# A change to a kernel

A Trainium2 kernel in raw Bass. Each change is traced through the code before it is run; then its result is given, and at the end why.

## The inputs

From the reference program:

~~~python
kernel_name = 'mk_conv_attn_hybrid_d2_conv_nchw384_r2_3d1904'
~~~

The reference program's inputs, by name, type and shape:

~~~text
x: float32 [16, 192, 32, 32]
L0_conv_ln_g: float32 [192, 32, 32]
L0_conv_ln_b: float32 [192, 32, 32]
L0_conv_wq_p: float32 [8, 24, 24]
L0_conv_bq_p: float32 [8, 24]
L0_conv_wq_d: float32 [192, 1, 3, 3]
L0_conv_bq_d: float32 [192]
L0_conv_wk_p: float32 [8, 24, 24]
L0_conv_bk_p: float32 [8, 24]
L0_conv_wk_d: float32 [192, 1, 3, 3]
L0_conv_bk_d: float32 [192]
L0_conv_wv_p: float32 [8, 24, 24]
L0_conv_bv_p: float32 [8, 24]
L0_conv_wv_d: float32 [192, 1, 3, 3]
L0_conv_bv_d: float32 [192]
L0_conv_alpha: float32 [8]
L0_conv_w_f: float32 [192, 192]
L0_conv_b_f: float32 [192]
L1_attn_W_qkv: float32 [576, 192]
L1_attn_W_proj: float32 [192, 192]
L1_attn_b_proj: float32 [192]
L1_ffn_gate_w: float32 [192, 4]
L1_ffn_gate_b: float32 [4]
L1_ffn_w1: float32 [4, 192, 768]
L1_ffn_b1: float32 [4, 768]
L1_ffn_w2: float32 [4, 768, 192]
L1_ffn_b2: float32 [4, 192]
~~~

## The kernel

This version passes the check below. Parts that the changes do not touch are left out, as marked.

~~~python
from contextlib import ExitStack
import concourse.bass as bass
from concourse import mybir
F32 = mybir.dt.float32
F32R = mybir.dt.float32r
BF16 = mybir.dt.bfloat16
I32 = mybir.dt.int32
U32 = mybir.dt.uint32
ALU = mybir.AluOpType
ACT = mybir.ActivationFunctionType
AX = mybir.AxisListType.X
NEG = -3.0e38
P = 128
BANK = 512
def hybrid_block_kernel(nc, x, ln_g, ln_b, conv_w, conv_bias_row, conv_taps, conv_bias, alpha_rows, w_f_t, b_f,
                        w_qkv_a, w_qkv_b, w_proj, w_proj_t, b_proj, gate_w_a, gate_w_b, gate_b, w1_a, w1_b, b1_t,
                        w2, b2, out):
    B, C, SH, SW = x.shape
    N = SH * SW
    NC = N // P
# ... lines 21 to 31 left out
    H, D = 6, C // 6
    PAIR_GROUPS = 3
    SCALE = float(D) ** -0.5
# ... lines 35 to 37 left out
    CB = C - P
    CE = C + E
    QC = N // BANK
    TPC = BANK // P
    PAIRS = NH // 2
    W = 32
    ROUNDS = [(kind, n) for f in range(2) for kind, n in (("pair", 2 * f), ("pair", 2 * f + 1), ("values", f))]
    NR = len(ROUNDS)
    assert (N, C, CB, QC, HC * NH) == (1024, 192, 64, 2, C) and KROWS[0] <= P
    NBLK = 2 * B * N // BANK + E - 1
    OPENED = 2 * N // BANK
# ... lines 49 to 52 left out
    EARLY = 5
    FRONT = EARLY + E
    FRONT_COL = NBLK + 1
# ... lines 56 to 64 stand in the diff
        place = [0]
        def at(name, shape, dt, offset):
            return nc.alloc_sbuf_tensor_at(name, shape, dt, offset=base + offset)
# ... lines 68 to 72 left out
        def sb(name, shape, dt=F32):
            t = at(name, shape, dt, place[0])
            place[0] += size(shape, dt)
            return t
        def sb_split(name, shape):
            hi = sb(name + "_hi", shape, F32R)
            src = at(name + "_src", shape, F32, place[0])
# ... lines 80 to 85 left out
        x_sb = at("x_sb", [HALF, 2, N], F32, 2 * (PAIRS - 1) * RING)
        lng = at("lng", [HALF, 2, N], F32, 2 * PAIRS * RING)
        lnb = at("lnb", [HALF, 2, N], F32, 2 * PAIRS * RING + 4 * 2 * N)
        assert 2 * PAIRS * RING + 2 * 4 * 2 * N <= place[0]
# ... lines 90 to 95 stand in the diff
        TAB = U + size([P, E, BL], F32)
        tab = at("tab", [1, TABLE], I32, TAB)
        assert TAB + size([1, TABLE], I32) <= place[0]
        wqa_hi, wqa_lo, wqa_src = sb_split("wqkv_a", [P, 3 * C])
        wqb_hi, wqb_lo, wqb_src = sb_split("wqkv_b", [P, 3 * C])
        wf_t = sb("wf_t", [2 * W, PAIRS, CE])
# ... lines 102 to 114 left out
        block_mask = sb("block_mask", [P, 2 * W])
        ones_avg = sb("ones_avg", [HALF, HALF])
        earlier = sb("earlier", [P, P])
        ones128 = sb("ones128", [P, P])
        before = sb("before", [P, E, E])
        before_k = sb("before_k", [P, NC, NC])
        opens = sb("opens", [P, NBLK // 2])
        minus_half = sb("minus_half", [P, 8])
        pstat = sb("pstat", [HALF, 4, 6])
        pmv = sb("pmv", [HALF, 2])
        img = sb("img", [HALF, 8])
        lm = sb("lm", [P, 2, 2 * W])
        mix = sb("mix", [P, 2, CE])
        sm = sb("sm", [P, 8])
# ... lines 129 to 131 left out
        tmv2 = sb("tmv2", [P, NC, 2])
        rstd2 = sb("rstd2", [P, 2, NC])
# ... lines 134 to 141 left out
        t_sb = sb("t_sb", [P, NC, CE])
        xn = at("xn", [HALF, 2, N], F32, place[0])
        v_sb = at("v_sb", [P, NC, C], F32, place[0])
        norm_sb = at("norm_sb", [P, 2 * P], F32, place[0] + 4 * NC * C)
        aT = at("aT", [P, 2 * P], F32, place[0] + 4 * NC * C + 4 * 2 * P)
        place[0] += 4 * 2 * N
        book_at = place[0]
# ... lines 149 to 159 left out
        is_open, at_place = book("is_open", [FRONT, E]), book("at_place", [FRONT, FRONT])
        front_key, front_rank = book("front_key", [FRONT]), book("front_rank", [FRONT])
        front = book("front", [2 * FRONT])
        assert booked[0] <= place[0]
        R_T = place[0]
        T0 = sb("T0_hi", [P, N], F32R)
        T1 = sb("T1", [P, N], F32R)
        T2 = sb("T2_lo", [P, N], F32R)
        NP = 3
        p_sb = [at(f"p_sb{n}", [P, N], F32, R_T + 4096 * n) for n in range(NP)]
        R = place[0]
        K = 1024
# ... lines 172 to 178 stand in the diff
            routed_at[0] += size([P] + shape, F32)
            return t
        gs, gx, gate, chosen, rank = (rt(name, [NC, E]) for name in "gs gx gate chosen rank".split())
        gcmp, geq = rt("gcmp", [NC, E, E]), rt("geq", [NC, E, E])
        ahead_of = at("ahead_of", [P, NC, E, NC], F32, routed_at[0] - 2 * 4 * NC * E * E)
        gsum, rowsum = rt("gsum", [NC, 4]), rt("rowsum", [E])
# ... lines 185 to 191 stand in the diff
        QKl = at("QKl", [P, 3, N], F32R, R + 60 * K)
        vp = at("vp", [P, 2, N], F32, R + 54 * K)
        PT = [at(f"PT{h}", [P, NC, P], F32, R + (48 + 4 * h) * K) for h in range(H)]
        A_END = R + 72 * K
        assert base + A_END <= nc.sbuf_usable_end, (base + A_END, nc.sbuf_usable_end)
        wp_src = [at(f"wp_src{i}", [P, C], F32, R + 65 * K + 768 * i) for i in range(4)]
        bp_src = at("bp_src", [P, 2], F32, R + 69 * K)
        bp_row = at("bp_row", [P, 2, P], F32, R + 70 * K)
        bpb = at("bpb", [P, C], F32, R + 71 * K)
        wtap = [at(f"wtap{s}", [P, NH, CM], F32, R + 54 * K + 3 * K * s) for s in range(2)]
        mask_wide = at("mask_wide", [P, P], F32, R + 68 * K)
# ... lines 203 to 220 stand in the diff
        g_lo = sb("g_lo", [P, 2, BANK], F32R)
        y_sb2 = [sb(f"y_rows{n}", [P, TPC, C]) for n in range(2)]
        got = [sb(f"got{n}", [P, TPC, 2, C]) for n in range(2)]
# ... lines 224 to 226 left out
        assert base + place[0] <= nc.sbuf_usable_end, (base + place[0], nc.sbuf_usable_end)
        cur_early = at("cur_early", [P, 4 * W1L], F32R, place[0] - 2 * 4 * (BANK + BANK))
        assert place[0] - 2 * 4 * (BANK + BANK) + 4 * 4 * W1L <= A_END
        ctx.enter_context(nc.sbuf_tensor("whole_map", [P, max(A_END, place[0]) // 4], F32))
        ps = ctx.enter_context(nc.psum_tensor("ps", [P, 8 * BANK], F32))
        def bank(b, n=1):
            return ps[:, b * BANK:(b + n) * BANK]
        def sem(name):
            return ctx.enter_context(nc.semaphore(name))
        def sems(text):
            return map(sem, text.split())
        conv_ps, qkT_ps, logit_ps, attnT_ps, mix_ps, y_ps = sems("conv_ps qkT_ps logit_ps attnT_ps mix_ps y_ps")
        lnT_ps, qk_ps, v_ps, s_ps, pT_ps, pv_ps, norm_ps, o_ps, stat_ps, count_ps = sems(
            "lnT_ps qk_ps v_ps s_ps pT_ps pv_ps norm_ps o_ps stat_ps count_ps")
        conv_sb, e_sb, mix_sb, T_hi, qk_hi, v_done, exp_sb, PT_act, norm_cp, gexp_sb = sems(
            "conv_sb e_sb mix_sb T_hi qk_hi v_done exp_sb PT_act norm_cp gexp_sb")
        chain, qkT_sb, qkT_sb2, lm_sb, attn_sb, attnT_sb, y_sb, veps, xhat_sb, T_lo, qk_lo, mx_sb, PT_dve, linv_sb, at_sb, o_sb = sems(
            "chain qkT_sb qkT_sb2 lm_sb attn_sb attnT_sb y_sb veps xhat_sb T_lo qk_lo mx_sb PT_dve linv_sb at_sb o_sb")
        xtwice_sb = sem("xtwice_sb")
        veps2, xhat2_sb, gsub, rowsum_sb, count_sb, slot_sb, table_sb = sems(
            "veps2 xhat2_sb gsub rowsum_sb count_sb slot_sb table_sb")
        xstat, img_veps, xg_sb, xn_sb, xn_flat, wide_sb, rstd_sb, rstd2_sb, tb_sb, img_rstd = sems(
            "xstat img_veps xg_sb xn_sb xn_flat wide_sb rstd_sb rstd2_sb tb_sb img_rstd")
        ring_ld = [sem(f"ring_ld{p}") for p in range(PAIRS)]
        WAVES = [(0, 2 * P), (2 * P, BANK), (BANK, N)]
        key_ld = [[sem(f"key_ld{w}_{j}") for j in range(2)] for w in range(3)]
        query_ld = [[sem(f"query_ld{w}_{j}") for j in range(2)] for w in range(3)]
        x_ld, t_st, sent, cleared, dram_written = sems("x_ld t_st sent cleared dram_written")
        scr_w = [sem(f"scr_w{h}") for h in range(2)]
        w_ld = {k: sem("w_ld_" + k) for k in "conv small proj qkv ln mask gate zero w1a w1b w2 bias".split()}
# ... lines 257 to 268 stand in the diff
        got_ld = [sem(f"got_ld{n}") for n in range(2)]
        tt_ld = [sem(f"tt_ld{n}") for n in range(2)]
        out_st = [sem(f"out_st{n}") for n in range(2)]
        block = ctx.enter_context(nc.Block())
        def rows_of(i):
            return xhat2_at[i + 1 == B]
# ... lines 275 to 282 left out
        def last_opened(i):
            return min(OPENED * (i + 1) + E - 1, NBLK) - 1
# ... lines 285 to 299 left out
        def clear_blocks(sp, i):
            for r in range(last_opened(i - 1) + 1 if i else 0, last_opened(i) + 1):
                sp.dma_start(routed[BANK * r:BANK * (r + 1), :], zero_rows[:, :]).then_inc(cleared, 16)
# ... lines 303 to 306 left out
        def load_queries(queue, w, j, r, part):
            cols, half = slice(*WAVES[w]), WAVES[w][0] // BANK
            inside_half = slice(WAVES[w][0] - BANK * half, WAVES[w][1] - BANK * half)
            queue.dma_start(QS[D * r:D * (r + 1), half, j:H:2, inside_half].bitcast(F32),
# ... lines 311 to 337 left out
        def newly_scored():
            ahead, with_unit, n = [0, 1, 2], [], 3
            for m in range(NU):
                mine = []
                while n < NU and n <= m + (2 if wide_unit(n) else 3):
                    mine.append(n)
                    n += 1
                with_unit.append(mine)
# ... lines 346 to 348 left out
        class Passage:
# ... lines 350 to 362 left out
            def done(self, n, eng):
# ... lines 364 to 386 left out
        UNITS = [(i, c) for i in range(B) for c in range(QC)]
        def finish_block(u):
            i, c = UNITS[u]
            return max(OPENED * (i + 1) + E - 1, FRONT) + 2 + c
# ... lines 391 to 394 left out
        UNIT_OF = {finish_block(u): u for u in range(len(UNITS))}
# ... lines 396 to 402 left out
        LATE = 7
        LATE_USES = []
# ... lines 405 to 413 left out
        def _(sp):
# ... lines 415 to 442 left out
            sp.dma_start(zero_rows.rearrange("(p k) c -> p (k c)", k=TPC), zeros[:, :]).then_inc(w_ld["zero"], 16)
            sp.wait_ge(w_ld["zero"], 16)
            clear_blocks(sp, 0)
            for i in range(B):
                if i:
                    sp.wait_ge(o_sb, NC * i)
                    sp.dma_start(tokens[i - 1], t_sb[:, :, 0:C]).then_inc(t_st, 16)
# ... lines 450 to 469 left out
                if i:
                    sp.wait_ge(sent, SENT * i)
# ... lines 472 to 489 left out
            def block_rows_of(what, r):
                if r >= FRONT:
                    return what[BANK * r:BANK * (r + 1), :]
                col = FRONT_COL + FRONT + r
                row = sp.value_load(tab[0:1, col:col + 1], min_val=0, max_val=BANK * (FRONT - 1))
                return what[bass.ds(row, BANK), :]
            def load_weights(r):
# ... lines 497 to 499 left out
                sp.dma_start(weights_of(r)[:, :].bitcast(F32), w_all[:, bass.ds(expert, 1), 0:4 * W1L].rearrange("p e f -> p (e f)").bitcast(F32)
                             ).then_inc(cur_ld[r % 2], 16)
# ... lines 502 to 521 stand in the diff
                sp.wait_ge(outs_sb, 2 * u + 1)
                sp.dma_start(o_img[0:P, :], outs_a[u % 2][:, :]).then_inc(out_st[u % 2], 16)
                sp.wait_ge(outs_sb, 2 * u + 2)
                sp.dma_start(o_img[P:C, :], outs_b[u % 2][:, :]).then_inc(out_st[u % 2], 16)
            sp.wait_ge(front_sb, 1)
            sp.wait_ge(sent, SENT * (B - 1))
# ... lines 528 to 535 left out
            sp.wait_ge(o_sb, NC * B)
            sp.dma_start(tokens[B - 1], t_sb[:, :, 0:C]).then_inc(t_st, 16)
            for r in range(NBLK):
# ... lines 539 to 567 stand in the diff
            g.memset(wconv[0][:, :, :], 0.0)
            g.memset(wconv[1][:, :, :], 0.0)
            g.memset(wtap[0][:, :, :], 0.0)
# ... lines 571 to 582 left out
            g.memset(zeros[:, :], 0.0)
# ... lines 584 to 589 left out
            g.memset(ident_bf[:, :], 0.0)
            g.memset(held[:, :], 0.0)
            g.memset(nblk[:, :, :], 0.0)
# ... lines 593 to 598 stand in the diff
                g.affine_select(out=m[:, :], in_=m[:, :], compare_op=ALU.not_equal, fill=1.0, base=0,
                                pattern=[[-1, P]], channel_multiplier=1)
            g.affine_select(out=keep_q[:, :], in_=keep_q[:, :], compare_op=ALU.is_ge, fill=NEG, base=0,
                            pattern=[[-1, P]], channel_multiplier=1)
            g.affine_select(out=earlier[:, :], in_=earlier[:, :], compare_op=ALU.is_ge, fill=0.0, base=-1,
                            pattern=[[1, P]], channel_multiplier=-1)
            g.affine_select(out=before[:, :, :], in_=before[:, :, :], compare_op=ALU.is_ge, fill=1.0, base=0,
                            pattern=[[-1, E], [1, E]], channel_multiplier=0)
            g.affine_select(out=before_k[:, :, :], in_=before_k[:, :, :], compare_op=ALU.is_ge, fill=1.0, base=0,
                            pattern=[[-1, NC], [1, NC]], channel_multiplier=0)
            bm = mask_wide[:, :].rearrange("p (h c) -> p h c", c=W)
            g.affine_select(out=bm, in_=bm, compare_op=ALU.is_ge, fill=NEG, base=0,
                            pattern=[[-W, P // W], [0, W]], channel_multiplier=1).then_inc(setup_pool, 1)
            pool.wait_ge(setup_pool, 6)
            g.affine_select(out=bm, in_=bm, compare_op=ALU.is_ge, fill=NEG, base=W - 1,
                            pattern=[[W, P // W], [0, W]], channel_multiplier=-1).then_inc(mask_rows, 1)
            pool.wait_ge(mask_rows, 1)
            g.affine_select(out=bm, in_=bm, compare_op=ALU.is_ge, fill=NEG, base=HC - 1,
                            pattern=[[0, P // W], [-1, W]], channel_multiplier=0).then_inc(setup_pool, 1)
            pool.wait_ge(setup_pool, 7)
            pool.wait_ge(img_rstd, 1)
            g.iota(order_r[TP, :], [[1, NBLK]], base=0, channel_multiplier=0, allow_small_or_imprecise_dtypes=True)
            g.memset(d_expert[TP, 1:E], 1.0)
            g.memset(d_expert[TP, 0:1], float(1 - E))
            g.memset(tab_f[TP, :], float(E - 1)).then_inc(setup_pool, 1)
            pool.wait_ge(setup_pool, 8)
            def token_rstd(i, j):
                pool.wait_ge(veps, 2 * i + j + 1)
                ch = slice(TPC * j, TPC * (j + 1))
                g.tensor_tensor(rstd[:, 1, ch], rstd[:, 0, ch], minus_half[:, 0:TPC], ALU.pow).then_inc(rstd_sb, 1)
            def token_rstd2(i, j):
                pool.wait_ge(veps2, 2 * i + j + 1)
                ch = slice(TPC * j, TPC * (j + 1))
                g.tensor_tensor(rstd2[:, 1, ch], rstd2[:, 0, ch], minus_half[:, 0:TPC], ALU.pow).then_inc(rstd2_sb, 1)
# ... lines 633 to 640 left out
            def split_weights(hi, lo, src, last=False):
                g.tensor_copy(hi, src).then_inc(w_hi, 1)
                halves[0] += 1
                pool.wait_ge(w_hi, halves[0])
# ... lines 645 to 654 left out
            def split_behind(qc):
# ... lines 656 to 665 left out
                    split_first(1, 1)
                    split_second(1)
                if qc in (5, 6):
# ... lines 669 to 684 stand in the diff
                g.tensor_tensor(t_sb[:, ch, :], t_sb[:, ch, :],
                                b2p_bc[:, :].unsqueeze(1).to_broadcast([P, TPC, CE]), ALU.add).then_inc(tb_sb, 1)
# ... lines 687 to 699 stand in the diff
                    load_queries(g, 0, j, 2, QKh)
                pool.wait_ge(qk_lo, NQ * i + PAIR_GROUPS)
# ... lines 702 to 708 stand in the diff
                    if qc == 0:
                        output_bias(i, 1)
                    if qc == 2 and i + 1 < B:
# ... lines 712 to 718 left out
            def copy_biases(r):
                expert = pool.value_load(tab[0:1, expert_col(r):expert_col(r) + 1], min_val=0, max_val=E - 1)
                if r >= 2:
# ... lines 722 to 761 stand in the diff
            links = [0]
            def link(ins):
                links[0] += 1
                ins.then_inc(chain, 1)
                dve.wait_ge(chain, links[0])
# ... lines 767 to 774 left out
            def deviation(i, at_bank):
# ... lines 776 to 779 left out
                link(v.tensor_tensor(img[:, 2:3], img[:, 1:2], img[:, 1:2], ALU.mult))
# ... lines 781 to 784 left out
            def gain(i, h):
                if i == 0 and h == 0:
                    dve.wait_ge(w_ld["ln"], 32)
                v.scalar_tensor_tensor(out=x_sb[:, h, :], in0=x_sb[:, h, :], scalar=img[:, 0:1],
                                       in1=lng[:, h, :], op0=ALU.subtract, op1=ALU.mult).then_inc(xg_sb, 1)
            def shift(i, h):
# ... lines 791 to 797 left out
                rows = lambda a: a.rearrange("p (a b) -> p a b", b=SW)
                v.scalar_tensor_tensor(out=interior(h), in0=rows(x_sb[:, h, :]), scalar=img[:, 5:6],
                                       in1=rows(lnb[:, h, :]), op0=ALU.mult, op1=ALU.add).then_inc(xn_sb, 1)
# ... lines 801 to 812 left out
            v.tensor_tensor(block_mask[:, :], mask_wide[:, 0:2 * W], mask_wide[:, 2 * W:P], ALU.max)
            v.tensor_copy(ident_r[:, :], ident[:, :]).then_inc(setup_dve, 1)
            dve.wait_ge(w_ld["conv"], 16 * (2 * len(TAPS) + 4))
            for s in range(2):
                ins = v.tensor_tensor(wconv[s][:, :, 0:CM], wconv[s][:, :, 0:CM], wtap[s][:, :, :], ALU.mult)
            ins.then_inc(setup_dve, 1)
            dve.wait_ge(w_ld["proj"], 16 * 7)
            for k, rows in enumerate((P, CB)):
                v.tensor_copy(bp_row[0:rows, k, :], bp_src[0:rows, k:k + 1].to_broadcast([rows, P])
# ... lines 822 to 827 left out
            def split_qkv(hi, lo, src):
                dve.wait_ge(w_ld["qkv"], 32)
                queries = src[:, 0:2 * C].rearrange("p (f r) -> p f r", r=P)[:, :, 0:2 * D]
                link(v.tensor_scalar(queries, queries, SCALE, None, ALU.mult))
                link(v.tensor_copy(hi[:, :], src[:, :]))
                link(v.tensor_tensor(lo[:, :], src[:, :], hi[:, :].bitcast(F32), ALU.subtract))
            def gate_columns(of, rows):
                link(v.tensor_tensor(gtmp[0:rows, :, :], of[:, 0:C].unsqueeze(1).to_broadcast([rows, E, C]),
                                     gw_bc[0:rows, :, :].rearrange("p c e -> p e c"), ALU.mult))
                link(v.tensor_reduce(of[:, C:CE], gtmp[0:rows, :, :], AX, ALU.add))
            def finish_setup(step):
                if step == 0:
# ... lines 840 to 843 left out
                    gate_columns(wf_t[:, 0, :], 2 * W)
# ... lines 845 to 868 left out
            def channel_attention(i, f):
                dve.wait_ge(e_sb, 2 * i + f + 1)
                link(v.reciprocal(sm[:, 4 + f:5 + f], sm[:, 2 + f:3 + f]))
                v.tensor_scalar(lm[:, f, :], lm[:, f, :], sm[:, 4 + f:5 + f], None, ALU.mult).then_inc(attn_sb, 1)
            def transposed_attention(i, f):
                dve.wait_ge(attnT_ps, 2 * i + f + 1)
                v.tensor_copy(attn_t[:, f, :], bank(6 + f)[0:2 * W, P:2 * P]).then_inc(attnT_sb, 1)
            def token_stats(i, k, done, count, mv, veps_of, signal):
                dve.wait_ge(done, NC * i + count)
                ins = v.bn_stats(tstat[:, k, :], t_sb[:, k, 0:C])
# ... lines 879 to 887 left out
            def normed(i, j):
                dve.wait_ge(rstd_sb, 2 * i + j + 1)
                for k in range(TPC * j, TPC * (j + 1)):
                    v.tensor_scalar(xhat[j][:, k % TPC, 0:C], t_sb[:, k, 0:C], tmv[:, k, 0:1], rstd[:, 1, k:k + 1],
                                    ALU.subtract, ALU.mult).then_inc(xhat_sb, 1)
# ... lines 893 to 907 left out
            def channel_mixed(i, k):
# ... lines 909 to 911 left out
                v.tensor_tensor(t_sb[:, k, :], bank(token_bank(k))[:, 0:CE], bf_bc[:, :], ALU.add).then_inc(y_sb, 1)
# ... lines 913 to 934 left out
            def weighted(i, qc):
# ... lines 936 to 939 left out
                if qc:
                    v.tensor_tensor(aT[:, :], acc_of(qc)[:, 0:2 * P], norm_sb[:, :], ALU.mult).then_inc(at_sb, 1)
                else:
                    v.tensor_tensor(aT[:, 0:P], acc_of(qc)[:, 0:P], norm_sb[:, 0:P], ALU.mult)
                    v.tensor_tensor(aT[0:2 * D, P:2 * P], acc_of(qc)[0:2 * D, P:2 * P], norm_sb[0:2 * D, P:2 * P],
                                    ALU.mult).then_inc(at_sb, 1)
            def attended(i, k):
# ... lines 947 to 949 left out
                v.tensor_tensor(t_sb[:, k, :], acc_of(k)[:, 0:CE], t_sb[:, k, :], ALU.add).then_inc(o_sb, 1)
            def second_stats(i, k):
                token_stats(i, k, o_sb, k + 1, tmv2, rstd2, veps2)
            def second_normed(i, j):
                dve.wait_ge(rstd2_sb, 2 * i + j + 1)
# ... lines 955 to 961 stand in the diff
                dve.wait_ge(rstd2_sb, 2 * (i + 1))
                link(v.tensor_tensor(gs[:, :, :], gtotal[:, :].unsqueeze(1).to_broadcast([P, NC, E]),
                                     bc(tmv2[:, :, 0]), ALU.mult))
                link(v.tensor_tensor(gs[:, :, :], t_sb[:, :, C:CE], gs[:, :, :], ALU.subtract))
                link(v.tensor_tensor(gs[:, :, :], gs[:, :, :], bc(rstd2[:, 1, :]), ALU.mult))
# ... lines 967 to 969 left out
            def routing(i):
# ... lines 971 to 973 left out
                for e in range(E):
                    o, m = other[:, :, e, :], mine[:, :, e, :]
                    v.tensor_tensor(gcmp[:, :, e, :], o, m, ALU.is_gt)
                    last_eq = v.tensor_tensor(geq[:, :, e, :], o, m, ALU.is_equal)
                link(last_eq)
                for e in range(E):
                    last_eq = v.tensor_tensor(geq[:, :, e, :], geq[:, :, e, :],
                                              before[:, e, :].unsqueeze(1).to_broadcast([P, NC, E]), ALU.mult)
# ... lines 982 to 987 left out
            def gate_weights(i):
                v.tensor_reduce(gsum[:, :, 2], gx[:, :, :], AX, ALU.add)
                link(v.tensor_tensor(gate[:, :, :], chosen[:, :, :], gx[:, :, :], ALU.mult))
                link(v.tensor_reduce(gsum[:, :, 1], gate[:, :, :], AX, ALU.add))
                link(v.scalar_tensor_tensor(out=gsum[:, :, 3], in0=gsum[:, :, 2], scalar=1e-9, in1=gsum[:, :, 1],
                                            op0=ALU.mult, op1=ALU.add))
                link(v.reciprocal(gsum[:, :, 1], gsum[:, :, 3]))
                link(v.tensor_tensor(gate[:, :, :], gate[:, :, :], bc(gsum[:, :, 1]), ALU.mult))
            def row_ranks(i):
                link(v.tensor_tensor(ahead_of[:, :, :, :],
                                     chosen[:, :, :].rearrange("p m e -> p e m").unsqueeze(1).to_broadcast([P, NC, E, NC]),
                                     before_k[:, :, :].unsqueeze(2).to_broadcast([P, NC, E, NC]), ALU.mult))
                link(v.tensor_reduce(rank[:, :, :], ahead_of[:, :, :, :], AX, ALU.add))
            bk = lambda a: a.unsqueeze(1).to_broadcast([P, NC, E])
            def open_blocks(i):
                old, new = nblk[:, i % 2, :], nblk[:, (i + 1) % 2, :]
                opening, first, in_old, in_new, edge, ahead = (seg[:, n, :] for n in range(6))
# ... lines 1005 to 1015 left out
                link(v.tensor_tensor(pairs, before[:, :, :], opening.unsqueeze(1).to_broadcast([P, E, E]), ALU.mult))
                link(v.tensor_reduce(first, pairs, AX, ALU.add))
                link(v.tensor_tensor(first, first, total_b[:, :].to_broadcast([P, E]), ALU.add))
                v.tensor_tensor(total_b[:, :], first[:, E - 1:E], opening[:, E - 1:E], ALU.add)
                v.tensor_tensor(in_new, first, old, ALU.subtract)
                v.tensor_scalar(edge, old, float(BANK), None, ALU.mult)
                link(v.tensor_tensor(in_old, last_blk[:, :], old, ALU.subtract))
                link(v.tensor_scalar(in_old, in_old, 1.0, float(BANK), ALU.add, ALU.mult))
                link(v.scalar_tensor_tensor(out=in_new, in0=in_new, scalar=float(BANK), in1=in_old,
                                            op0=ALU.mult, op1=ALU.subtract))
            def block_rows(i):
                opening, first, in_old, in_new, edge, ahead = (seg[:, n, :] for n in range(6))
                link(v.tensor_tensor(cand[:, 0, :, :], rank[:, :, :], bk(edge), ALU.is_ge))
                link(v.tensor_tensor(cand[:, 0, :, :], cand[:, 0, :, :], bk(in_new), ALU.mult))
# ... lines 1030 to 1032 left out
            def slots(i):
                cols = slice(NC * i, NC * (i + 1))
                v.scalar_tensor_tensor(out=cand[:, 0, :, :], in0=rank[:, :, :], scalar=BIG, in1=chosen[:, :, :],
                                       op0=ALU.subtract, op1=ALU.mult)
                link(v.tensor_tensor(cand[:, 1, :, :], rank[:, :, :], chosen[:, :, :], ALU.mult))
# ... lines 1038 to 1040 left out
                v.tensor_copy(slot[:, :, cols], pick[:, :, :]).then_inc(slot_sb, 1)
            def shares(i):
                cols = slice(NC * i, NC * (i + 1))
                link(v.tensor_tensor(cand[:, 0, :, :], rank[:, :, :], bc(pick[:, 0, :]), ALU.is_equal))
                link(v.tensor_tensor(cand[:, 0, :, :], cand[:, 0, :, :], gate[:, :, :], ALU.mult))
# ... lines 1046 to 1048 left out
            def block_table(i):
                opening, first, fresh, last = seg[:, 0, :], seg[:, 1, :], seg[:, 6, :], seg[:, 7, :]
# ... lines 1051 to 1062 left out
            def front_table():
# ... lines 1064 to 1078 left out
                v.tensor_copy(tab[:, FRONT_COL:TABLE], front[TP, :]).then_inc(front_sb, 1)
# ... lines 1080 to 1206 left out
                if n == 13:
                    shares(B - 1)
            def low_part(n):
# ... lines 1210 to 1215 stand in the diff
                    v.tensor_tensor(X2[r % 2][:, :], bank(LATE), X0[r % 2][:, :].bitcast(F32), ALU.subtract
                                    ).then_inc(xT_lo, 1)
                else:
                    v.tensor_tensor(X1[r % 2][64:P, :], bank(LATE)[64:P, :], X1[r % 2][64:P, :].bitcast(F32),
                                    ALU.subtract).then_inc(xT_lo, 1)
            def answer(r, pair):
                dve.wait_ge(acc_ps, 2 * r + pair + 1)
# ... lines 1223 to 1229 stand in the diff
                for tt in (2 * pair, 2 * pair + 1):
                    dve.wait_ge(y_acc, TPC * r + tt + 1)
                    ins = v.tensor_tensor(y_sb2[r % 2][:, tt, :], bank(acc_bank(r, tt))[:, C:2 * C],
                                          y_sb2[r % 2][:, tt, :], ALU.add)
                ins.then_inc(yrow_sb, 1)
            def combine(u, kk, a):
                i, c = UNITS[u]
# ... lines 1237 to 1243 stand in the diff
                                       scalar=share[:, a, col:col + 1], in1=tt_sb[u % 2][:, kk, :],
                                       op0=ALU.mult, op1=ALU.add).then_inc(comb, 1)
            TERMS = [(kk, a) for a in range(2) for kk in range(TPC)]
# ... lines 1247 to 1252 stand in the diff
                    answer(r - 1, 0)
                low_part(n)
                if j == 0 and r:
                    answer(r - 1, 1)
# ... lines 1257 to 1262 stand in the diff
                if j in (1, 2, 3) and r in UNIT_OF:
                    for kk, a in TERMS[2 * j:2 * j + 2]:
                        combine(UNIT_OF[r], kk, a)
            for pair in range(2):
                answer(NBLK - 1, pair)
            for u in range(len(UNITS)):
                if finish_block(u) >= NBLK:
                    for kk, a in TERMS:
                        combine(u, kk, a)
        @block.scalar
        def _(act):
            a = nc.scalar
            def conv_out(i, r):
                kind, n = ROUNDS[r]
                act.wait_ge(conv_ps, NR * i + r + 1)
                if kind == "pair" and n >= 2:
# ... lines 1279 to 1281 left out
                col = n if kind == "pair" else PAIRS + n
                dst = qk_pair[n % 2][:, :] if kind == "pair" else vp[:, n, :]
                a.activation(dst, bank(2 * (r % 2), 2), ACT.Identity, bias=convb[:, col:col + 1]).then_inc(conv_sb, 1)
# ... lines 1285 to 1341 left out
            for j in range(2):
                a.dma_start(convb[W * j:W * j + HC, 0:PAIRS], conv_bias[0:HC, j:NH:2],
                            allow_slow_non_contiguous=True).then_inc(w_ld["small"], 16)
                a.dma_start(convb[W * (2 + j):W * (2 + j) + HC, 0:PAIRS], conv_bias[W:W + HC, j:NH:2],
# ... lines 1346 to 1402 left out
            def high_x(r, half):
                act.wait_ge(xT_ps, 2 * r + half + 1)
                if r >= 2:
                    act.wait_ge(up_ps, J * (r - 1))
                a.activation((X0, X1)[half][r % 2][:, :], bank(LATE), ACT.Copy).then_inc(xT_hi, 1)
            def outputs(u, part):
# ... lines 1409 to 1411 left out
                dst, rows = ((outs_a, P), (outs_b, CB))[part]
                a.activation(dst[u % 2][:, :], bank(LATE)[0:rows, :], ACT.Copy).then_inc(outs_sb, 1)
# ... lines 1414 to 1440 left out
        def _(pe):
# ... lines 1442 to 1459 left out
            def conv(i, r):
                kind, n = ROUNDS[r]
# ... lines 1462 to 1504 left out
            def attention_transpose(i, f):
                pe.wait_ge(attn_sb, 2 * i + f + 1)
                t.transpose(bank(6 + f)[0:2 * W, P:2 * P], lm[:, f, :], ident[:, :]).then_inc(attnT_ps, 1)
# ... lines 1508 to 1600 left out
            def blocks_taken(i, n):
                pe.wait_ge(PT_act, N_ACT * i + passage(i).done(n, "act"))
                pe.wait_ge(PT_dve, N_DVE * i + passage(i).done(n, "dve"))
# ... lines 1604 to 1629 left out
            def output_projection(i, qc):
                pe.wait_ge(at_sb, NC * i + qc + 1)
                rows = P if qc else 2 * D
# ... lines 1633 to 1722 left out
            pe.wait_ge(front_sb, 1)
            def late_free(use):
# ... lines 1725 to 1727 left out
                kind, idx, part = LATE_USES[n - 1]
                if kind == "x":
                    pe.wait_ge(xT_lo, 2 * idx + part + 1)
                    pe.wait_ge(xT_hi, 2 * idx + part + 1)
                elif kind == "count":
                    pe.wait_ge(count_sb, B)
                else:
                    pe.wait_ge(outs_sb, 2 * idx + part + 1)
            def x_transposes(r, half):
                late_free(("x", r, half))
# ... lines 1738 to 1744 stand in the diff
                late_free(("out", u, part))
                pe.wait_ge(comb, 2 * TPC * (u + 1))
                c0, rows = ((0, P), (P, CB))[part]
                for kk in range(TPC):
                    last = t.transpose(bank(LATE)[0:rows, P * kk:P * (kk + 1)], tt_sb[u % 2][:, kk, c0:c0 + rows],
# ... lines 1750 to 1765 left out
            def down(n, pairs, expert):
                r, j = n // J, n % J
                w2j = w_all[:, bass.ds(expert, 1), 4 * W1L + 2 * C * j:4 * W1L + 2 * C * (j + 1)].rearrange(
                    "p e f -> p (e f)")
                pe.wait_ge(gelu_sb, n + 1)
                for pair in pairs:
                    for tt in (2 * pair, 2 * pair + 1):
                        if j == 0:
                            pos = TPC * r + tt - 5
                            if pos >= 0:
                                pe.wait_ge(yrow_sb, 2 * (pos // TPC) + pos % TPC // 2 + 1)
                        t.matmul(bank(acc_bank(r, tt))[:, 0:2 * C], g_hi[:, n % 2, P * tt:P * (tt + 1)], w2j,
# ... lines 1778 to 1780 left out
                    for tt in (2 * pair, 2 * pair + 1):
                        last = t.matmul(bank(acc_bank(r, tt))[:, 0:C], g_lo[:, n % 2, P * tt:P * (tt + 1)],
# ... lines 1783 to 1787 left out
            for half in range(2):
                x_transposes(0, half)
            up(0)
            for n in range(NT):
                r, j = n // J, n % J
                begins = r > 0 and j == 0
                if r == FRONT and j == 0:
# ... lines 1795 to 1801 left out
                if j in (4, 5) and r in UNIT_OF:
                    out_transposes(UNIT_OF[r], j - 4)
# ... lines 1804 to 1811 left out
            for u in range(len(UNITS)):
                if finish_block(u) >= NBLK:
                    for part in range(2):
                        out_transposes(u, part)
def kernel(**inputs):
# ... lines 1817 to 1823 left out
    def per_kind(parts):
        pad = np.zeros(parts[0].shape[:-1] + (32 - hc,), f)
        return np.ascontiguousarray(np.concatenate([parts[0], pad, parts[1], pad, parts[2]], axis=-1))
# ... lines 1827 to 1858 left out
~~~

## The check

Each version is built for the chip and then run in the instruction-level simulator with its race detector on. The run must end, and the outputs must be finite and agree with the reference within bounds. A version can fail by a data race, a semaphore race, a deadlock, NaN or inf, wrong values, a read of memory that it has not written, or a refusal by the build. The simulator fills memory that was never written with NaN and refuses most reads of bytes that still belong to an earlier tile.

## Change 1, to the kernel above

~~~diff
--- before.py
+++ after.py
@@ -56,9 +56,11 @@
     TABLE = FRONT_COL + 2 * FRONT
     scratch = nc.dram_tensor("padded_scratch", [C, XP], F32, kind="Internal").ap()
     inside_taps = nc.dram_tensor("inside_taps", [len(TAPS), SL], F32, kind="Internal").ap()
-    routed = nc.dram_tensor("routed_rows", [NBLK * BANK, C], F32, kind="Internal").ap()
-    answers = nc.dram_tensor("expert_rows", [NBLK * BANK, C], F32, kind="Internal").ap()
-    zero_rows = nc.dram_tensor("zero_rows", [BANK, C], F32, kind="Internal").ap()
+    RW = C + 1
+    PLACES = 2 * B * N
+    routed = nc.dram_tensor("routed_rows", [NBLK * BANK, RW], F32, kind="Internal").ap()
+    answers = nc.dram_tensor("expert_rows", [PLACES + 2 * BANK, C], F32, kind="Internal").ap()
+    zero_rows = nc.dram_tensor("zero_rows", [BANK, RW], F32, kind="Internal").ap()
     tokens = nc.dram_tensor("token_rows", [B, P, NC, C], F32, kind="Internal").ap()
     with ExitStack() as ctx:
         base = (nc.sbuf_base + 31) // 32 * 32
@@ -90,6 +92,7 @@
         ident = sb("ident", [P, P])
         slot = sb("slot", [P, 2, B * NC], U32)
         share = sb("share", [P, 2, B * NC])
+        unused_place = sb("unused_place", [P, 2, TPC])
         U = place[0]
         wconv = [sb(f"wconv{s}", [P, NH, 3 * W]) for s in range(2)]
         wb_all = at("wb_all", [P, E, BL], F32, U)
@@ -172,7 +175,7 @@
         QS = at("QS", [P, 2, H, BANK], F32R, R)
         qkt = at("qkt", [P, NC, PAIRS, P], F32, R)
         xhat = [at(f"xhat{j}", [P, TPC, 2 * P], F32, R + (68, 12)[j] * K) for j in range(2)]
-        xhat2_at = [at("xhat2_0", [P, NC, C], F32, R + 16 * K)]
+        xhat2_at = [at("xhat2_0", [P, NC, RW], F32, R + 16 * K)]
         routed_at = [R + 48 * K]
         def rt(name, shape):
             t = at(name, [P] + shape, F32, routed_at[0])
@@ -185,7 +188,7 @@
         cand, pick = rt("cand", [2, NC, E]), rt("pick", [2, NC])
         opened, seg = rt("opened", [E, NBLK // 2]), rt("seg", [8, E])
         assert routed_at[0] <= R + 52 * K
-        attn_t = at("attn_t", [2 * W, 2, P], F32, R + 22 * K)
+        attn_t = at("attn_t", [2 * W, 2, P], F32, R + 23 * K)
         KS = at("KS", [P, H, N], F32R, R + 24 * K)
         qk_pair = [at(f"qk_pair{s}", [P, N], F32, R_T + 4 * K * s) for s in range(2)]
         QKh = at("QKh", [P, 3, N], F32R, R + 48 * K)
@@ -203,18 +206,20 @@
         inside = at("inside", [1, XP], F32, R + 60 * K)
         gw_bc = at("gate_w_bc", [P, C, E], F32, R + 51 * K)
         gtmp = at("gate_products", [P, E, C], F32, R_T + 8 * K)
-        zeros = at("zeros", [P, TPC * C], F32, R + 48 * K)
+        zeros = at("zeros", [P, TPC * RW], F32, R + 40 * K)
         place[0] = TAB + size([1, TABLE], I32)
         bcur = [sb(f"bcur{n}", [P, BL]) for n in range(2)]
         cur = [sb(f"cur{n}", [P, 4 * W1L], F32R) for n in range(2)]
         assert place[0] <= book_end
         place[0] = book_end
-        xgt = [sb(f"xgt{n}", [P, TPC, 2 * P]) for n in range(3)]
+        xgt = [sb(f"xgt{n}", [P, TPC, 1 + 2 * P]) for n in range(3)]
+        answer_place = [sb(f"answer_place{n}", [P, TPC], U32) for n in range(4)]
+        filler = sb("filler", [P, TPC])
         X0 = [sb(f"X0_hi{n}", [P, BANK], F32R) for n in range(2)]
         X1 = [sb(f"X1_{n}", [P, BANK], F32R) for n in range(2)]
         X2 = [sb(f"X2_lo{n}", [P, BANK], F32R) for n in range(2)]
-        xhat2_at.append(at("xhat2_1", [P, NC, C], F32, place[0]))
-        assert place[0] + 4 * NC * C <= R + 12 * K
+        xhat2_at.append(at("xhat2_1", [P, NC, RW], F32, place[0]))
+        assert place[0] + 4 * NC * RW <= R + 12 * K
         place[0] = max(place[0], R + 22 * K)
         g32 = sb("g32", [P, 2, BANK])
         g_hi = sb("g_hi", [P, 2, BANK], F32R)
@@ -257,12 +262,13 @@
         setup_pool, inside_zero, mask_rows, setup_dve, setup_pe, w_split = sems(
             "setup_pool inside_zero mask_rows setup_dve setup_pe w_split")
         RING_LOADS = 16 * len(TAPS)
+        ANSWERED = 16 * TPC
         STACK_LOADS = 16 * 3
         SENT = 16 * 2 * NC
         bcur_sb, xT_ps, xT_hi, xT_lo, up_ps, gelu_sb, lo_sb, down_ps, acc_ps, y_acc, yrow_sb = sems(
             "bcur_sb xT_ps xT_hi xT_lo up_ps gelu_sb lo_sb down_ps acc_ps y_acc yrow_sb")
         outT_ps, outs_sb, comb = sems("outT_ps outs_sb comb")
-        w_hi, front_sb = sem("w_hi"), sem("front_sb")
+        w_hi, front_sb, ids_sb, place_sb = sems("w_hi front_sb ids_sb place_sb")
         xgt_ld = [sem(f"xgt_ld{n}") for n in range(3)]
         cur_ld = [sem(f"cur_ld{n}") for n in range(2)]
         yrow_st = [sem(f"yrow_st{n}") for n in range(2)]
@@ -502,20 +508,25 @@
             def load_block(r):
                 if r >= 3:
                     sp.wait_ge(xT_ps, 2 * (r - 2))
+                    sp.wait_ge(place_sb, r - 2)
                 rows = block_rows_of(routed, r).rearrange("(p k) c -> p k c", k=TPC)
-                sp.dma_start(xgt[r % 3][:, :, 0:C], rows).then_inc(xgt_ld[r % 3], 16)
-                sp.dma_start(xgt[r % 3][:, :, C:2 * P], rows[:, :, P:C]).then_inc(xgt_ld[r % 3], 16)
-            def store_block(r):
-                sp.wait_ge(yrow_sb, 2 * (r + 1))
-                if r >= 2:
-                    sp.wait_ge(yrow_st[r % 2], 16 * (r // 2))
-                sp.dma_start(block_rows_of(answers, r).rearrange("(p k) c -> p k c", k=TPC),
-                             y_sb2[r % 2][:, :, :]).then_inc(yrow_st[r % 2], 16)
+                sp.dma_start(xgt[r % 3][:, :, 0:RW], rows).then_inc(xgt_ld[r % 3], 16)
+                sp.dma_start(xgt[r % 3][:, :, RW:1 + 2 * P], rows[:, :, 1 + P:RW]).then_inc(xgt_ld[r % 3], 16)
             def load_tokens(u):
                 i, c = UNITS[u]
                 if u >= 2:
                     sp.wait_ge(outT_ps, 2 * (u - 1))
                 sp.dma_start(tt_sb[u % 2][:, :, :], tokens[i, :, TPC * c:TPC * (c + 1), :]).then_inc(tt_ld[u % 2], 16)
+            def load_answers(u):
+                i, c = UNITS[u]
+                stored = max(last_opened(i), FRONT - 1)
+                for n in range(2):
+                    sp.wait_ge(yrow_st[n], ANSWERED * ((stored + 2 - n) // 2))
+                if u >= 2:
+                    sp.wait_ge(comb, 2 * TPC * (u - 1))
+                first = 2 * (N * i + BANK * c)
+                sp.dma_start(got[u % 2][:, :, :, :], answers[first:first + 2 * BANK, :].rearrange(
+                    "(k p a) c -> p k a c", p=P, a=2)).then_inc(got_ld[u % 2], 16)
             def store_output(u):
                 i, c = UNITS[u]
                 o_img = out[i].rearrange("c a b -> c (a b)")[:, BANK * c:BANK * (c + 1)]
@@ -539,29 +550,30 @@
                 if r + 1 == EARLY:
                     sp.wait_ge(t_st, 16 * B)
                     sp.wait_ge(table_sb, 1)
-                if r + 2 == EARLY:
-                    sp.wait_ge(sent, SENT * B)
                 if r + 1 < NBLK:
                     load_weights(r + 1)
                 if r + 1 in UNIT_OF:
                     load_tokens(UNIT_OF[r + 1])
-                if r:
-                    store_block(r - 1)
+                    load_answers(UNIT_OF[r + 1])
                 if r - 1 in UNIT_OF:
                     store_output(UNIT_OF[r - 1])
+                if r + 2 == EARLY:
+                    sp.wait_ge(sent, SENT * B)
                 if 1 <= r and r + 2 < NBLK:
                     load_block(r + 2)
-            store_block(NBLK - 1)
             for u in range(len(UNITS)):
                 if finish_block(u) >= NBLK:
                     load_tokens(u)
+            for u in range(len(UNITS)):
+                if finish_block(u) >= NBLK:
+                    load_answers(u)
             for u in range(len(UNITS)):
                 if finish_block(u) >= NBLK - 1:
                     store_output(u)
             for n in range(2):
                 sp.wait_ge(out_st[n], 32 * len(UNITS) // 2)
             for n in range(2):
-                sp.wait_ge(yrow_st[n], 16 * ((NBLK + 1 - n) // 2))
+                sp.wait_ge(yrow_st[n], ANSWERED * ((NBLK + 1 - n) // 2))
         @block.gpsimd
         def _(pool):
             g = nc.gpsimd
@@ -593,6 +605,8 @@
             g.memset(last_blk[:, :], 0.0)
             g.memset(total_b[:, :], 0.0)
             g.iota(opens[:, :], [[BANK, NBLK // 2]], base=0, channel_multiplier=0, allow_small_or_imprecise_dtypes=True)
+            g.iota(unused_place[:, :, :], [[BANK, 2], [1, TPC]], base=0, channel_multiplier=TPC,
+                   allow_small_or_imprecise_dtypes=True)
             g.memset(keep_q[:, :], 0.0).then_inc(setup_pool, 1)
             pool.wait_ge(setup_pool, 5)
             for m in (ident, ident_bf):
@@ -669,16 +683,24 @@
                     split_first(qc - 3, 0)
                     split_first(qc - 3, 1)
                     split_second(qc - 3)
-            def send(i, first, end):
-                pool.wait_ge(xhat2_sb, NC * i + end)
-                if first == 0:
+            def answer_ids(i, a, first, end):
+                pool.wait_ge(sent, SENT * i + 16 * end * a)
+                g.iota(rows_of(i)[:, first:end, 0:1], [[2 * P, end - first], [1, 1]],
+                       base=2 * (N * i + P * first) + a - PLACES, channel_multiplier=2,
+                       allow_small_or_imprecise_dtypes=True).then_inc(ids_sb, 1)
+            def send(i, a, first, end):
+                if (a, first) == (0, 0):
+                    pool.wait_ge(xhat2_sb, NC * (i + 1))
                     pool.wait_ge(slot_sb, i + 1)
                     pool.wait_ge(cleared, 16 * (last_opened(i) + 1))
+                    answer_ids(i, 0, 0, NC)
+                if a and first in (0, NC - 2):
+                    answer_ids(i, 1, first, NC - 2 if first == 0 else NC)
+                pool.wait_ge(ids_sb, 3 * i + (1 + (first >= NC - 2) if a else 0) + 1)
                 for k in range(first, end):
-                    for a in range(2):
-                        col = NC * i + k
-                        g.indirect_dma_start(routed[:, :], bass.IndirectOffsetOnAxis(ap=slot[:, a, col:col + 1], axis=0),
-                                             rows_of(i)[:, k, :], None).then_inc(sent, 16)
+                    col = NC * i + k
+                    g.indirect_dma_start(routed[:, :], bass.IndirectOffsetOnAxis(ap=slot[:, a, col:col + 1], axis=0),
+                                         rows_of(i)[:, k, :], None).then_inc(sent, 16)
             def output_bias(i, j):
                 ch = slice(TPC * j, TPC * (j + 1))
                 pool.wait_ge(xhat_sb, NC * i + TPC * (j + 1))
@@ -687,13 +709,14 @@
             for i in range(B):
                 unpad_image(pool, i)
                 if i:
-                    send(i - 1, 0, 3)
+                    send(i - 1, 0, 0, 6)
                 token_rstd(i, 0)
                 if i:
-                    send(i - 1, 3, 5)
+                    send(i - 1, 1, 0, 2)
+                    send(i - 1, 0, 6, NC)
                 token_rstd(i, 1)
                 if i:
-                    send(i - 1, 5, 6)
+                    send(i - 1, 1, 2, 4)
                 pool.wait_ge(qk_hi, NQ * i + PAIR_GROUPS)
                 for j in range(2):
                     load_queries(g, 0, j, 0, QKh)
@@ -702,7 +725,8 @@
                 for j in range(2):
                     load_queries(g, 0, j, 1, QKl)
                 if i:
-                    send(i - 1, 6, NC)
+                    send(i - 1, 1, 4, 6)
+                    send(i - 1, 1, 6, NC)
                 output_bias(i, 0)
                 for qc in range(NC):
                     inverse_wide(i, qc)
@@ -722,40 +746,33 @@
                     pool.wait_ge(yrow_sb, 2 * (r - 1))
                 g.tensor_copy(bcur[r % 2][:, :], wb_all[:, bass.ds(expert, 1), :].rearrange("p e f -> p (e f)")
                               ).then_inc(bcur_sb, 1)
-            def fetch(u):
-                i, c = UNITS[u]
-                last = last_opened(i)
-                done = max(last, FRONT - 1)
-                for n in range(2):
-                    pool.wait_ge(yrow_st[n], 16 * ((done + 2 - n) // 2))
-                if u >= 2:
-                    pool.wait_ge(comb, 2 * TPC * (u - 1))
-                for kk in range(TPC):
-                    for a in range(2):
-                        col = NC * i + TPC * c + kk
-                        g.indirect_dma_start(got[u % 2][:, kk, a, :], None, answers[0:BANK * (last + 1), :],
-                                             bass.IndirectOffsetOnAxis(ap=slot[:, a, col:col + 1], axis=0)
-                                             ).then_inc(got_ld[u % 2], 16)
+            def return_answers(r):
+                pool.wait_ge(place_sb, r + 1)
+                for tt in range(TPC):
+                    if tt % 2 == 0:
+                        pool.wait_ge(yrow_sb, 2 * r + tt // 2 + 1)
+                    g.indirect_dma_start(answers[:, :],
+                                         bass.IndirectOffsetOnAxis(ap=answer_place[r % 4][:, tt:tt + 1], axis=0),
+                                         y_sb2[r % 2][:, tt, :], None).then_inc(yrow_st[r % 2], 16)
             pool.wait_ge(w_ld["bias"], 32)
             pool.wait_ge(front_sb, 1)
             for r in range(2):
                 copy_biases(r)
             token_rstd2(B - 1, 1)
-            for r in range(2, EARLY - 1):
-                copy_biases(r)
-            send(B - 1, 0, 4)
-            copy_biases(EARLY - 1)
-            send(B - 1, 4, NC)
+            copy_biases(2)
+            return_answers(0)
+            send(B - 1, 0, 0, NC)
+            copy_biases(3)
+            return_answers(1)
+            send(B - 1, 1, 0, 6)
+            send(B - 1, 1, 6, NC)
             pool.wait_ge(t_st, 16 * B)
             pool.wait_ge(table_sb, 1)
-            for r in range(EARLY - 1, NBLK):
+            for r in range(3, NBLK):
                 if r + 1 < NBLK:
                     copy_biases(r + 1)
-                if r + 2 in UNIT_OF:
-                    fetch(UNIT_OF[r + 2])
-            for u in range(len(UNITS)):
-                if finish_block(u) >= NBLK + 2:
-                    fetch(u)
+                return_answers(r - 1)
+            return_answers(NBLK - 1)
         @block.vector
         def _(dve):
             v = nc.vector
@@ -955,7 +972,7 @@
                 if i and j == 0:
                     dve.wait_ge(sent, SENT * i)
                 for k in range(TPC * j, TPC * (j + 1)):
-                    v.tensor_scalar(rows_of(i)[:, k, :], t_sb[:, k, 0:C], tmv2[:, k, 0:1], rstd2[:, 1, k:k + 1],
+                    v.tensor_scalar(rows_of(i)[:, k, 1:RW], t_sb[:, k, 0:C], tmv2[:, k, 0:1], rstd2[:, 1, k:k + 1],
                                     ALU.subtract, ALU.mult).then_inc(xhat2_sb, 1)
             bc = lambda a: a.unsqueeze(2).to_broadcast([P, NC, E])
             def gating(i):
@@ -1210,6 +1227,13 @@
                 dve.wait_ge(gelu_sb, n + 1)
                 v.tensor_tensor(g_lo[:, n % 2, :], g32[:, n % 2, :], g_hi[:, n % 2, :].bitcast(F32),
                                 ALU.subtract).then_inc(lo_sb, 1)
+            def answer_places(r):
+                dve.wait_ge(xgt_ld[r % 3], 32 * (r // 3 + 1))
+                ids = xgt[r % 3][:, :, 0]
+                link(v.scalar_tensor_tensor(out=filler[:, :], in0=ids, scalar=0.0, in1=unused_place[:, r % 2, :],
+                                            op0=ALU.is_equal, op1=ALU.mult))
+                v.scalar_tensor_tensor(out=answer_place[r % 4][:, :], in0=ids, scalar=float(PLACES), in1=filler[:, :],
+                                       op0=ALU.add, op1=ALU.add).then_inc(place_sb, 1)
             def low_x(r, half):
                 dve.wait_ge(xT_hi, 2 * r + half + 1)
                 if half == 0:
@@ -1223,7 +1247,7 @@
                 if pair == 0:
                     dve.wait_ge(bcur_sb, r + 1)
                     if r >= 2:
-                        dve.wait_ge(yrow_st[r % 2], 16 * (r // 2))
+                        dve.wait_ge(yrow_st[r % 2], ANSWERED * (r // 2))
                 for tt in (2 * pair, 2 * pair + 1):
                     v.tensor_tensor(y_sb2[r % 2][:, tt, :], bank(acc_bank(r, tt))[:, 0:C], bcur[r % 2][:, J:BL],
                                     ALU.add).then_inc(y_acc, 1)
@@ -1237,7 +1261,7 @@
                 col = NC * i + TPC * c + kk
                 if (kk, a) == (0, 0):
                     dve.wait_ge(tt_ld[u % 2], 16 * (u // 2 + 1))
-                    dve.wait_ge(got_ld[u % 2], 16 * 2 * TPC * (u // 2 + 1))
+                    dve.wait_ge(got_ld[u % 2], 16 * (u // 2 + 1))
                 if a:
                     dve.wait_ge(comb, 2 * TPC * u + kk + 1)
                 v.scalar_tensor_tensor(out=tt_sb[u % 2][:, kk, :], in0=got[u % 2][:, kk, a, :],
@@ -1247,6 +1271,7 @@
             low_x(0, 0)
             gating(B - 1)
             low_x(0, 1)
+            answer_places(0)
             for n in range(NT):
                 r, j = n // J, n % J
                 if j == 0 and r:
@@ -1257,6 +1282,8 @@
                 late_route(n)
                 if j in (2, 4) and r + 1 < NBLK:
                     low_x(r + 1, j // 4)
+                if j == 4 and r + 1 < NBLK:
+                    answer_places(r + 1)
                 if j == J - 1 and r + 1 in UNIT_OF:
                     for kk, a in TERMS[0:2]:
                         combine(UNIT_OF[r + 1], kk, a)
@@ -1738,7 +1765,7 @@
                 if half == 0:
                     pe.wait_ge(xgt_ld[r % 3], 32 * (r // 3 + 1))
                 for tt in range(TPC):
-                    last = t.transpose(bank(LATE)[:, P * tt:P * (tt + 1)], xgt[r % 3][:, tt, P * half:P * (half + 1)],
+                    last = t.transpose(bank(LATE)[:, P * tt:P * (tt + 1)], xgt[r % 3][:, tt, 1 + P * half:1 + P * (half + 1)],
                                        ident[:, :])
                 last.then_inc(xT_ps, 1)
             def out_transposes(u, part):
~~~

### Trace

1. Hunks in order:
- `routed` and `zero_rows` rows widen to RW=193. `answers` becomes [PLACES+2*BANK, C].
- New `unused_place`.
- `xhat2_0` and `xhat2_1` get 193 columns.
- `attn_t` moves to R+23K. `zeros` moves to R+40K.
- `xgt` becomes [P,TPC,257]. New `answer_place` (4 slots) and `filler`.
- New constant `ANSWERED`=64 and semaphores `ids_sb`, `place_sb`.
- SP: `load_block` loads the id column, `store_block` goes, `load_answers` comes, and the `sent` wait moves.
- Pool: iota of `unused_place`; `answer_ids` and `send(i, a, first, end)` with a new order; `fetch` is replaced by `return_answers`.
- DVE: `second_normed` writes 1:RW; `answer_places` is new; the wait counts in `answer` and `combine` change.
- PE: transposes read `xgt` shifted by one column.

2. Layout. `xhat2_0` takes 8*193*4 = 6176 bytes from R+16K, ending 32 bytes past R+22K. `attn_t` takes 1K at R+23K and ends at R+24K, where KS begins. `zeros` takes 4*193*4 = 3088 bytes from R+40K, inside KS (R+24K to R+48K). SP waits `w_ld["zero"]` for 16 before the clears; the key loads' lines are left out. `xhat2_1` is bounded by its assert, whose sum cannot be formed from the printed lines.

3. Id values, with B=16, N=1024, PLACES=32768. The iota gives 2*(1024*i+128*k)+a-32768+2p, from -32768 to -1, so a real id is never 0. A cleared row has id 0, and `filler` becomes 4p+tt+512*(r%2), at most 1023. The destination is then at most 33791, inside 33792 rows. `load_answers` reads "(k p a) c" from 2*(N*i+512*c), which matches. The arithmetic is right.

4. `xgt` columns. The loads fill 0:193 and 193:257, the latter from columns 129:193 of the row (64 each). The transposes read 1:129 and 129:257. Every byte is written first. The id column is freed for reuse by `place_sb >= r-2`, which covers block r-3.

5. Could `answer_place` (4 slots) be overwritten while in use? `answer_places(r+1)` runs at j=4 of block r and reuses the slot of r-3. DVE has by then run `answer(r-1, 0)`, which waits `yrow_st[(r-1)%2] >= 64*((r-1)//2)`, so the return of r-3 is complete. Closed by that wait. `filler` is written through `link` before it is read.

6. Could the new Pool order deadlock? `return_answers(0)` needs DVE `answer(0)` at r=1, with biases 0 and 1 already copied. `return_answers(1)` needs `answer(1)` at r=2, and `answer(2)` needs bias 2, copied before. SP waits `sent >= SENT*B` at r=3, just before `load_block(5)`, with blocks 0 to 4 already loaded. Pool's sends need nothing from block 5. `load_answers` waits for blocks up to `stored` and is issued at r = stored+2 or later, after `load_weights(r+1)`. No cycle appears.

7. Are the `yrow_st` waits exact? The four scatters of block r+2 on the same semaphore follow DVE's `answer(r+2)`, which has waited for all four of block r. One block per semaphore is in flight, so those waits are unambiguous.

8. Now `answer_ids` and `sent`. Each row tile is used twice: the a=0 sends read `rows_of(i)[:, k, :]` with the a=0 id, then the iota rewrites column 0 and the a=1 sends read it. Guard: `pool.wait_ge(sent, SENT * i + 16 * end * a)`. By hand for i=0, issued inside loop i=1:
- `send(0,0,0,6)`: six DMAs, k=0..5, a=0.
- `send(0,1,0,2)`: `answer_ids(0,1,0,6)` waits 96. Exactly six DMAs are issued, so 96 means all six. Then a=1, k=0,1: eight issued.
- `send(0,0,6,8)`: a=0, k=6,7: ten issued.
- `send(0,1,2,4)` and `send(0,1,4,6)`: four more, 14 issued, possible total 224.
- `send(0,1,6,8)`: `answer_ids(0,1,6,8)` waits 16*8 = 128.

9. Does 128 prove that the a=0 sends of k=6,7 have read their rows? Their issue positions are 9 and 10. Eight DMAs' worth of increments can come from positions 1 to 8, six a=0 and two a=1, or from later a=1 sends. Even with completion in issue order, 160 would be needed. Unless something else orders them, the iota then writes `rows_of(0)[:, 6:8, 0:1]` while those two sends may still read it.

10. Does another wait close it? Between `send(0,0,6,8)` and this iota, Pool's written waits are on `veps`, `ids_sb`, `qk_hi` and `qk_lo`, and none of them counts `sent`. The printed waits on `sent` elsewhere for image 0 ask for SENT = 256, which needs the a=1 sends of k=6,7 issued after the iota, so they cannot lie ahead of it. Some lines of that stretch are left out, but the counter's total at the wait follows from the printed calls.

11. The last image. `send(15,0,0,8)` issues eight DMAs, then `answer_ids(15,1,0,6)` waits 3840+96 with 128 issued. By the count alone, the increments of k=6 or 7 could fill the count for k=0..5. The Trainium skill's DMA page states that each of 16 engines posts its own increment, that in-flight DMAs sharing one semaphore can pass a wait early, and that nothing orders DMAs across the 16 engines. `answer_ids(15,1,6,8)` waits 3840+128 with 14 issued, so by the count alone the a=1 sends could meet it too.

12. `ids_sb` counts: a=0 waits 3i+1, a=1 waits 3i+2 for first<6 and 3i+3 for first=6. Each matches one iota, so these are exact.

13. Weighing. Ids, places, slot reuse and progress all close. The doubt is the partial wait on `sent` while more sends may be outstanding on it: 128 of a possible 224 for image 0, and 96 of 128 for the last image. By the count alone, different increments could meet it, and nothing in the printed lines orders the overwrite of the id column behind it. If nothing else orders the pair, this holds on every schedule as an ordering defect, though the values may come out right. The forecast is that the semaphore wait itself is named first; if the detector takes one queue's increments as ordered, the same spot for image 0 would appear as a data race on the id column.

Verdict before the run: it fails with a semaphore race (chance of passing: 13 in 100).

### Result

The version passed the check. It also gave the right result on a Trainium2 chip.

## Why change 1 passed

A near version failed with a data race:

~~~text
RaceCondition: Serialization hazard (Pool instruction with Q7 core 0 writing SBUF partitions 96-111 then Pool instruction with Q7 core 6 writing SBUF partitions 96-111): the earlier instruction is Pool instruction #44 and engine Pool is only synchronized with Pool instructions through #41 when the current instruction issues; two Q7 cores both reading, or both writing, the same 16 SBUF partitions at the same time can corrupt data and hang the Pool engine (seen on trn2 hardware). Make the Pool engine wait for the earlier instruction's completion before it issues the current one.
Earlier instruction:
[cut]
~~~

From that version to this one:

~~~diff
--- before.py
+++ after.py
@@ -93,4 +93,5 @@
         slot = sb("slot", [P, 2, B * NC], U32)
         share = sb("share", [P, 2, B * NC])
+        unused_place = sb("unused_place", [P, 2, TPC])
         U = place[0]
         wconv = [sb(f"wconv{s}", [P, NH, 3 * W]) for s in range(2)]
@@ -123,5 +124,4 @@
         opens = sb("opens", [P, NBLK // 2])
         minus_half = sb("minus_half", [P, 8])
-        unused_place = sb("unused_place", [P, 2, TPC])
         pstat = sb("pstat", [HALF, 4, 6])
         pmv = sb("pmv", [HALF, 2])
@@ -606,4 +606,6 @@
             g.memset(total_b[:, :], 0.0)
             g.iota(opens[:, :], [[BANK, NBLK // 2]], base=0, channel_multiplier=0, allow_small_or_imprecise_dtypes=True)
+            g.iota(unused_place[:, :, :], [[BANK, 2], [1, TPC]], base=0, channel_multiplier=TPC,
+                   allow_small_or_imprecise_dtypes=True)
             g.memset(keep_q[:, :], 0.0).then_inc(setup_pool, 1)
             pool.wait_ge(setup_pool, 5)
@@ -633,6 +635,4 @@
             g.memset(d_expert[TP, 1:E], 1.0)
             g.memset(d_expert[TP, 0:1], float(1 - E))
-            g.iota(unused_place[:, :, :], [[BANK, 2], [1, TPC]], base=0, channel_multiplier=TPC,
-                   allow_small_or_imprecise_dtypes=True)
             g.memset(tab_f[TP, :], float(E - 1)).then_inc(setup_pool, 1)
             pool.wait_ge(setup_pool, 8)
~~~

The kernel escapes the hazard in the message because the added `g.iota(unused_place[:, :, :], ...)` stands among whole-tile Pool setup operations that start at partition 0, so each Q7 core keeps to the same 16 partitions in all of them. `g.memset(keep_q[:, :], 0.0).then_inc(setup_pool, 1)` and `pool.wait_ge(setup_pool, 5)` follow it.

The near version issued the same iota between `g.memset(d_expert[TP, 0:1], float(1 - E))` and `g.memset(tab_f[TP, :], float(E - 1))`, with no wait between it and the `TP` operations before it. The message has core 0 and then core 6 writing partitions 96-111. A `TP` operand starting at 96 would give them to core 0; the whole-tile iota gives them to core 6. The instructions are not named: #44 is likely the second `d_expert` memset, the last of three `TP` operations after the synchronized #41, and the later one the iota.

Cores count from the operand's start partition, and the message gives the deciding rule: two cores may not both write the same 16 partitions unordered. The Trainium skill's GPSIMD page adds that consecutive Pool instructions are no barrier between cores. Here the `TP` operations come later, after `pool.wait_ge(setup_pool, 7)`.

The trace in hindsight. Step 1 listed the iota of `unused_place`, but no later step looked at its neighbours on Pool. The printed `TP` operands beside whole-tile ones invited that check, which would have given the real risk and its closure.

Steps 8 and 9 count correctly: for image 0, `pool.wait_ge(sent, SENT * i + 16 * end * a)` asks 128, while the a=0 sends of k=6,7 are the ninth and tenth. The skill's DMA page does warn about a semaphore shared by DMAs in flight. The passing version still contains this wait, and neither the checker nor the chip run failed on it. Why the checker accepts it is not shown. No overwrite landing before the read was reported.

Step 13 erred by turning that gap into a forecast that the checker would fail the version. Steps 9 and 10 show only that the count does not prove the order; no printed rule showed that the detector would report it.

To carry over. When a Pool compute instruction is added during setup, compare its start partition with those of the Pool instructions since the last wait that covers them; different starts can put two Q7 cores on the same 16 partitions. A semaphore threshold that leaves an order unproved is a risk, and not by itself a certain failure.
